# A change to a kernel

A Trainium2 kernel in Tile for eight cores. Each change is traced through the code before it is run; then its result is given, and at the end why.

## The inputs

From the reference program:

~~~python
kernel_name = 'mk_decoder_postln_d1_seqx_r4_eae3f8'
~~~

The reference program's inputs, by name, type and shape, before any split over the cores:

~~~text
x: bfloat16 [64, 128, 256]
ctx_768: bfloat16 [64, 128, 192]
L0_attn_time_decay: bfloat16 [256]
L0_attn_time_first: bfloat16 [256]
L0_attn_Wk: bfloat16 [256, 256]
L0_attn_Wv: bfloat16 [256, 256]
L0_attn_Wr: bfloat16 [256, 256]
L0_attn_Wo: bfloat16 [256, 256]
L0_attn_ln_gamma: bfloat16 [256]
L0_attn_ln_beta: bfloat16 [256]
L0_xattn_Wq: bfloat16 [256, 512]
L0_xattn_Wk: bfloat16 [192, 512]
L0_xattn_Wv: bfloat16 [192, 512]
L0_xattn_Wout: bfloat16 [512, 256]
L0_xattn_bout: bfloat16 [256]
L0_ffn_group_centroids: bfloat16 [8, 256]
L0_ffn_expert_centroids: bfloat16 [32, 256]
L0_ffn_bias: bfloat16 [32]
L0_ffn_wg: bfloat16 [32, 256, 512]
L0_ffn_wu: bfloat16 [32, 256, 512]
L0_ffn_wd: bfloat16 [32, 512, 256]
L0_ffn_sg: bfloat16 [256, 512]
L0_ffn_su: bfloat16 [256, 512]
L0_ffn_sd: bfloat16 [512, 256]
~~~

## The kernel

This version passes the check below.

~~~python
import numpy as np
import concourse.bass as bass
import concourse.tile as tile
from concourse import mybir
from concourse.masks import make_identity
F32 = mybir.dt.float32
BF = mybir.dt.bfloat16
I32 = mybir.dt.int32
U32 = mybir.dt.uint32
ALU = mybir.AluOpType
ACT = mybir.ActivationFunctionType
AX = mybir.AxisListType
NT = 8
D = 256
E = 32
CAP = 1280
LCAP = 1024
MAIN = 256
ROW = 132
OOB = 1 << 20
NP, NP3 = 5, 4
ENG = mybir.EngineType
def input_shard_spec():
    return {}
def kernel(tc, ins, outs):
    nc = tc.nc
    out = outs[0]
    pid_sp = nc.sync.partition_id()
    pid_v = nc.vector.partition_id()
    xbuf = nc.dram_tensor("xbuf_rows", [E * LCAP, ROW], F32)
    ybuf = nc.dram_tensor("ybuf_rows", [NT * 128 * 4, D], BF)
    with tc.sbuf_pool(name="const", bufs=1) as cp, \
         tc.sbuf_pool(name="wring", bufs=1) as wp:
        psT_cm = tc.psum_pool(name="psT", bufs=3)
        psT = psT_cm.__enter__()
        psP_cm = tc.psum_pool(name="psP", bufs=1)
        psP = psP_cm.__enter__()
        psM_cm = tc.psum_pool(name="psM", bufs=2)
        psM = psM_cm.__enter__()
        psG_cm = tc.psum_pool(name="psG", bufs=2)
        psG = psG_cm.__enter__()
        wgd = ins["L0_ffn_wg"].rearrange("e (kb p) h -> p e kb h", p=128)
        wud = ins["L0_ffn_wu"].rearrange("e (kb p) h -> p e kb h", p=128)
        wdd = ins["L0_ffn_wd"].rearrange("e (kb p) h -> p e kb h", p=128)
        def load_pair(pool, j):
            nb = {"wring": NP, "wring3": NP3}[pool.name]
            wg = pool.tile([128, 2, 2, 512], BF, name="wg", bufs=nb)
            wu = pool.tile([128, 2, 2, 512], BF, name="wu", bufs=nb)
            wd = pool.tile([128, 2, 4, D], BF, name="wd", bufs=nb)
            nc.sync.dma_start(out=wg[:], in_=wgd[:, 2 * j:2 * j + 2])
            nc.sync.dma_start(out=wu[:], in_=wud[:, 2 * j:2 * j + 2])
            nc.sync.dma_start(out=wd[:], in_=wdd[:, 2 * j:2 * j + 2])
            return wg, wu, wd
        wpairs = []
        with tc.sbuf_pool(name='pha1', bufs=1, side="right") as ap, tc.sbuf_pool(name='pha2', bufs=3, side="right") as sp:
            a1_cm = tc.sbuf_pool(name='pha3', bufs=1)
            a1 = a1_cm.__enter__()
            x_sb = a1.tile([128, NT, D], BF, name="x_sb")
            xv = ins["x"].rearrange("(i c) t d -> c t i d", c=8)
            for h in range(2):
                nc.sync.dma_start(out=x_sb[:, 4 * h:4 * h + 4, :], in_=xv[bass.ds(pid_sp, 1), :, 4 * h:4 * h + 4, :])
            vraw = a1.tile([8, 128], BF, name="vraw")
            for q, k in enumerate(("time_decay", "time_first", "ln_gamma", "ln_beta")):
                nc.scalar.dma_start(out=vraw[2 * q:2 * q + 2, :], in_=ins["L0_attn_" + k].rearrange("(db p) -> db p", p=128))
            watt = {}
            for n in ("Wk", "Wv", "Wr", "Wo"):
                watt[n] = a1.tile([128, 2, D], BF, name="raw" + n)
                nc.scalar.dma_start(out=watt[n][:], in_=ins["L0_attn_" + n].rearrange("(db p) c -> p db c", p=128))
            ctx_sb = a1.tile([128, NT, 192], BF, name="ctx_sb")
            cv = ins["ctx_768"].rearrange("(i c) t d -> c t i d", c=8)
            nc.sync.dma_start(out=ctx_sb[:], in_=cv[bass.ds(pid_sp, 1)])
            wq = a1.tile([128, 2, 512], BF, name="wq")
            nc.sync.dma_start(out=wq[:], in_=ins["L0_xattn_Wq"].rearrange("(kb p) h -> p kb h", p=128))
            wkx = a1.tile([128, 2, 512], BF, name="wkx")
            wvx = a1.tile([128, 2, 512], BF, name="wvx")
            for t, n in ((wkx, "L0_xattn_Wk"), (wvx, "L0_xattn_Wv")):
                nc.sync.dma_start(out=t[:, 0, :], in_=ins[n][0:128, :])
                nc.sync.dma_start(out=t[0:64, 1, :], in_=ins[n][128:192, :])
            wout = ap.tile([128, 4, D], BF, name="wout")
            nc.sync.dma_start(out=wout[:], in_=ins["L0_xattn_Wout"].rearrange("(kb p) h -> p kb h", p=128))
            bout = ap.tile([1, D], BF, name="bout")
            nc.sync.dma_start(out=bout[:], in_=ins["L0_xattn_bout"].rearrange("(o d) -> o d", o=1))
            cen = a1.tile([40, D], BF, name="cen")
            nc.sync.dma_start(out=cen[0:8, :], in_=ins["L0_ffn_group_centroids"][:, :])
            nc.sync.dma_start(out=cen[8:40, :], in_=ins["L0_ffn_expert_centroids"][:, :])
            ebias_b = ap.tile([128, E], BF, name="ebias_b")
            nc.sync.dma_start(out=ebias_b[:], in_=ins["L0_ffn_bias"].rearrange("(o d) -> o d", o=1).to_broadcast([128, E]))
            sg = cp.tile([128, 2, 512], BF, name="sg")
            su = cp.tile([128, 2, 512], BF, name="su")
            sd = cp.tile([128, 4, D], BF, name="sd")
            nc.sync.dma_start(out=sg[:], in_=ins["L0_ffn_sg"].rearrange("(kb p) h -> p kb h", p=128))
            nc.sync.dma_start(out=su[:], in_=ins["L0_ffn_su"].rearrange("(kb p) h -> p kb h", p=128))
            nc.sync.dma_start(out=sd[:], in_=ins["L0_ffn_sd"].rearrange("(kb p) h -> p kb h", p=128))
            nhalf = cp.tile([128, 8], F32, name="nhalf")
            nc.vector.memset(nhalf[:], -0.5)
            identb = cp.tile([128, 128], BF, name="identb")
            make_identity(nc, identb[:])
            identf = ap.tile([128, 128], F32, name="identf")
            make_identity(nc, identf[:])
            ut = ap.tile([128, 128], BF, name="ut")
            nc.gpsimd.memset(ut[:], 1.0)
            nc.gpsimd.affine_select(out=ut[:], in_=ut[:], compare_op=ALU.is_gt, fill=0.0, base=0,
                                    pattern=[[1, 128]], channel_multiplier=-1)
            ones128 = ap.tile([128, 128], BF, name="ones128")
            nc.vector.memset(ones128[:], 1.0)
            ebase = ap.tile([1, E], BF, name="ebase")
            nc.gpsimd.iota(ebase[:], pattern=[[LCAP, E]], base=0, channel_multiplier=0, allow_small_or_imprecise_dtypes=True)
            eidx = ap.tile([128, E], F32, name="eidx")
            nc.gpsimd.iota(eidx[:], pattern=[[1, E]], base=0, channel_multiplier=0, allow_small_or_imprecise_dtypes=True)
            dest = ap.tile([128, NT, 4], F32, name="dest")
            nc.gpsimd.iota(dest[:], pattern=[[512, NT], [1, 4]], base=0, channel_multiplier=4, allow_small_or_imprecise_dtypes=True)
            rowid = ap.tile([128, 8], F32, name="rowid")
            nc.gpsimd.iota(rowid[:], pattern=[[128, 8]], base=0, channel_multiplier=1, allow_small_or_imprecise_dtypes=True)
            zrow = a1.tile([128, 264], F32, name="zrow")
            nc.vector.memset(zrow[:], 0.0)
            ebias = ap.tile([128, E], F32, name="ebias")
            nc.gpsimd.tensor_copy(ebias[:], ebias_b[:])
            vps = psG.tile([128, 8], BF, name="gg")
            nc.tensor.transpose(vps[:], vraw[:], identb[0:8, 0:8])
            vf = a1.tile([128, 8], F32, name="vf")
            nc.scalar.copy(vf[:], vps[:])
            gamf, betf = vf[:, 4:6], vf[:, 6:8]
            sgv = a1.tile([128, 4], F32, name="sgv")
            nc.scalar.activation(sgv[:], vf[:, 0:4], ACT.Tanh, scale=0.5)
            tdf, tfh = sgv[:, 0:2], sgv[:, 2:4]
            nc.vector.tensor_scalar(tdf, tdf, 0.5, 0.5, ALU.mult, ALU.add)
            nc.vector.tensor_scalar(tfh, tfh, 0.25, 0.25, ALU.mult, ALU.add)
            epsv = cp.tile([128, 2], F32, name="epsv")
            nc.vector.memset(epsv[:, 0:1], 1e-5)
            nc.vector.memset(epsv[:, 1:2], 1e-37)
            selh = ap.tile([8, 8, 128], BF, name="selh")
            nc.vector.memset(selh[:], 0.0)
            nc.gpsimd.affine_select(out=selh[:], in_=selh[:], compare_op=ALU.not_equal, fill=1.0, base=0,
                                    pattern=[[-1, 8], [0, 128]], channel_multiplier=1)
            zcol = a1.tile([128, 1], F32, name="zcol")
            nc.vector.memset(zcol[:], 0.0)
            Ed = a1.tile([128, 2, 128], F32, name="Ed")
            Fd = a1.tile([128, 2, 128], F32, name="Fd")
            for db in range(2):
                nc.vector.tensor_tensor_scan(Ed[:, db, :], tdf[:, db:db + 1].to_broadcast([128, 128]), zcol[:].to_broadcast([128, 128]), 0.5, ALU.mult, ALU.add)
                nc.vector.tensor_scalar(Fd[:, db, :], Ed[:, db, :], -1.0, tfh[:, db:db + 1], ALU.mult, ALU.add)
            reset = a1.tile([128, 4, 128], F32, name="reset")
            nc.vector.memset(reset[:], 1.0)
            nc.vector.memset(reset[:, :, 0:1], 0.0)
            yz = ybuf[:, :].rearrange("(q p r) d -> q p (r d)", p=128, r=8)
            xz = xbuf[:, :].rearrange("(e q p r) w -> q p e (r w)", e=E, p=128, q=LCAP // MAIN)
            for e in range(0, E, 4):
                nc.sync.dma_start(out=xz[0][:, e:e + 4], in_=zrow[:].unsqueeze(1).to_broadcast([128, 4, 264]))
            for q in range(4):
                nc.sync.dma_start(out=yz[q].rearrange("p (r d) -> p r d", r=4), in_=zrow[:, 0:256].bitcast(BF).unsqueeze(1).to_broadcast([128, 4, 512]))
            for j in range(NP):
                wpairs.append(load_pair(wp if j < 2 * NP + NP3 else wp3, j))
            wT = {}
            for n in ("Wk", "Wv", "Wr", "Wo"):
                wT[n] = a1.tile([128, 2, D], BF, name=n + "T")
                pt = psG.tile([128, 2, D], BF, name="gg")
                for cb in range(2):
                    for db in range(2):
                        nc.tensor.transpose(pt[:, cb, db * 128:(db + 1) * 128], watt[n][:, db, cb * 128:(cb + 1) * 128], identb[:])
                nc.any.tensor_copy(wT[n][:], pt[:])
            cenf = a1.tile([40, D], F32, name="cenf")
            cjunk = a1.tile([40, D], BF, name="cjunk")
            css = a1.tile([40, 1], F32, name="css")
            nc.vector.tensor_copy(cenf[:], cen[:])
            nc.scalar.activation(cjunk[:], cenf[:], ACT.Square, accum_out=css[:])
            nc.vector.tensor_scalar(css[:], css[:], 1e-24, None, ALU.max)
            nc.gpsimd.tensor_tensor(css[:], css[:], nhalf[0:40, 0:1], ALU.pow)
            nc.vector.tensor_scalar(cenf[:], cenf[:], css[:], None, ALU.mult)
            cT = ap.tile([128, 2, 40], F32, name="cT")
            pc = psG.tile([128, 2, 40], F32, name="gg")
            for cb in range(2):
                nc.tensor.transpose(pc[:, cb, :], cenf[:, cb * 128:(cb + 1) * 128], identf[0:40, 0:40])
            nc.vector.tensor_copy(cT[:], pc[:])
            x1 = cp.tile([128, NT, D], F32, name="x1")
            x2 = cp.tile([128, NT, D], F32, name="x2")
            x2Tb = cp.tile([128, 2, NT * 128], BF, name="x2Tb")
            v_all = ap.tile([128, NT, 8, 64], BF, name="v_all")
            selacc = ap.tile([128, NT + 1, E], BF, name="selacc")
            nc.vector.memset(selacc[:, 0, :], 0.0)
            cnt_sb = ap.tile([128, NT], F32, name="cnt_sb")
            nc.vector.memset(cnt_sb[:], 0.0)
            scatters = []
            def ln_stats(src, n, tag):
                st = sp.tile([128, n, 6], F32, name=tag + "st")
                mv = sp.tile([128, n, 2], F32, name=tag + "mv")
                for j in range(n):
                    nc.vector.bn_stats(st[:, j, :], src[j])
                    nc.vector.bn_aggr(mv[:, j, :], st[:, j, :])
                rs = sp.tile([128, n], F32, name=tag + "rs")
                nc.vector.tensor_scalar(rs[:], mv[:, :, 1], 1e-5, None, ALU.add)
                nc.gpsimd.tensor_tensor(rs[:], rs[:], nhalf[:, 0:n], ALU.pow)
                return mv, rs
            def stage1(g):
                tl = (2 * g, 2 * g + 1)
                pool, tag = (psT, "tt") if g == 1 else (psG, "gg")
                xn = a1.tile([128, 2, D], BF, name="xn", bufs=2)
                mv, rs = ln_stats([x_sb[:, i, :] for i in tl], 2, "l1")
                if g == 0:
                    for j, i in enumerate(tl):
                        nc.vector.tensor_scalar(xn[:, j, :], x_sb[:, i, :], mv[:, j, 0:1], rs[:, j:j + 1], ALU.subtract, ALU.mult)
                else:
                    nb1 = sp.tile([128, 2], F32, name="l1nb")
                    nc.vector.scalar_tensor_tensor(nb1[:], mv[:, :, 0], -1.0, rs[:], ALU.mult, ALU.mult)
                    for j, i in enumerate(tl):
                        nc.scalar.activation(xn[:, j, :], x_sb[:, i, :], ACT.Identity, scale=rs[:, j:j + 1], bias=nb1[:, j:j + 1])
                xnT = a1.tile([128, 2, 256], BF, name="xnT", bufs=2)
                pt = pool.tile([128, 2, 256], BF, name=tag)
                for cb in range(2):
                    for j in range(2):
                        nc.tensor.transpose(pt[:, cb, j * 128:(j + 1) * 128], xn[:, j, cb * 128:(cb + 1) * 128], identb[:])
                    nc.scalar.activation(xnT[:, cb, :], pt[:, cb, :], ACT.Identity, scale=gamf[:, cb:cb + 1], bias=betf[:, cb:cb + 1])
                ps = {}
                for n in ("Wk", "Wv", "Wr"):
                    ps[n] = pool.tile([128, 2, 256], F32, name=tag)
                    for db in range(2):
                        for cb in range(2):
                            nc.tensor.matmul(ps[n][:, db, :], wT[n][:, cb, db * 128:(db + 1) * 128], xnT[:, cb, :], start=cb == 0, stop=cb == 1)
                    if n == "Wk":
                        ksb = a1.tile([128, 512], F32, name="ksb", bufs=2)
                        nc.scalar.copy(ksb[:], ps[n][:].rearrange("p a b -> p (a b)"))
                    if n == "Wv":
                        kv = a1.tile([128, 512], F32, name="kv", bufs=2)
                        nc.vector.tensor_tensor(kv[:], ksb[:], ps[n][:].rearrange("p a b -> p (a b)"), ALU.mult)
                th = a1.tile([128, 512], BF, name="th", bufs=2)
                nc.scalar.activation(th[:], ps["Wr"][:].rearrange("p a b -> p (a b)"), ACT.Tanh, scale=0.5)
                def seg(t):
                    return t[:].rearrange("p (a j b) -> p a j b", a=2, j=2)
                def rows2(t):
                    return t[:].unsqueeze(2).to_broadcast([128, 2, 2, 128])
                nc.vector.tensor_tensor(seg(ksb), seg(kv), rows2(Ed), ALU.mult)
                nc.gpsimd.tensor_tensor(seg(kv), seg(kv), rows2(Fd), ALU.mult)
                S = a1.tile([128, 512], F32, name="S", bufs=2)
                nc.vector.tensor_tensor_scan(S[:], reset[:].rearrange("p a b -> p (a b)"), ksb[:], 0.0, ALU.mult, ALU.add)
                eng = nc.vector if g < 2 else nc.gpsimd
                eng.tensor_tensor(S[:], S[:], kv[:], ALU.add)
                oT = a1.tile([128, 2, 256], BF, name="oT", bufs=2)
                nc.vector.scalar_tensor_tensor(oT[:].rearrange("p a b -> p (a b)"), th[:], 1.0, S[:], ALU.add, ALU.mult)
                pa = pool.tile([128, 2, D], F32, name=tag)
                for j in range(2):
                    for cb in range(2):
                        nc.tensor.matmul(pa[:, j, :], oT[:, cb, j * 128:(j + 1) * 128], wT["Wo"][:, cb, :], start=cb == 0, stop=cb == 1)
                nc.vector.tensor_tensor(x1[:, 2 * g:2 * g + 2, :], pa[:], x_sb[:, 2 * g:2 * g + 2, :], ALU.add)
                mv, rs = ln_stats([x1[:, i, :] for i in tl], 2, "l2")
                nb = sp.tile([128, 2], F32, name="l2nb")
                nc.vector.scalar_tensor_tensor(nb[:], mv[:, :, 0], -1.0, rs[:], ALU.mult, ALU.mult)
                x1b = a1.tile([128, 2, D], BF, name="x1b", bufs=2)
                for j, i in enumerate(tl):
                    nc.scalar.activation(x1b[:, j, :], x1[:, i, :], ACT.Identity, scale=rs[:, j:j + 1], bias=nb[:, j:j + 1])
                return x1b, rs
            def proj_kv(g):
                tl = (2 * g, 2 * g + 1)
                pool, tag = (psM, "sc") if g < 2 else (psG, "gg")
                cxT = a1.tile([128, 2, 256], BF, name="cxT", bufs=2)
                pt = pool.tile([128, 2, 256], BF, name=tag)
                for j, i in enumerate(tl):
                    nc.tensor.transpose(pt[:, 0, j * 128:(j + 1) * 128], ctx_sb[:, i, 0:128], identb[:])
                    nc.tensor.transpose(pt[0:64, 1, j * 128:(j + 1) * 128], ctx_sb[:, i, 128:192], identb[:])
                nc.scalar.copy(cxT[:, 0, :], pt[:, 0, :])
                nc.scalar.copy(cxT[0:64, 1, :], pt[0:64, 1, :])
                kT = sp.tile([128, 4, 256], BF, name="kT")
                for h2 in range(2):
                    pk = pool.tile([128, 2, 256], F32, name=tag)
                    for q in range(2):
                        hb = 2 * h2 + q
                        nc.tensor.matmul(pk[:, q, :], wkx[:, 0, hb * 128:(hb + 1) * 128], cxT[:, 0, :], start=True, stop=False)
                        nc.tensor.matmul(pk[:, q, :], wkx[0:64, 1, hb * 128:(hb + 1) * 128], cxT[0:64, 1, :], start=False, stop=True)
                    nc.scalar.copy(kT[:, 2 * h2:2 * h2 + 2, :], pk[:])
                for j, i in enumerate(tl):
                    js = slice(j * 128, (j + 1) * 128)
                    pv = pool.tile([128, 512], F32, name=tag)
                    nc.tensor.matmul(pv[:], cxT[:, 0, js], wvx[:, 0, :], start=True, stop=False)
                    nc.tensor.matmul(pv[:], cxT[0:64, 1, js], wvx[0:64, 1, :], start=False, stop=True)
                    nc.scalar.copy(v_all[:, i], pv[:].rearrange("p (h d) -> p h d", h=8))
                return kT
            def proj_q(g, x1b):
                pool, tag = (psT, "tt") if g == 1 else (psG, "gg")
                x1T = a1.tile([128, 2, 256], BF, name="x1T", bufs=2)
                pt = pool.tile([128, 2, 256], BF, name=tag)
                for cb in range(2):
                    for j in range(2):
                        nc.tensor.transpose(pt[:, cb, j * 128:(j + 1) * 128], x1b[:, j, cb * 128:(cb + 1) * 128], identb[:])
                nc.scalar.copy(x1T[:], pt[:])
                qT = sp.tile([128, 4, 256], BF, name="qT")
                for h2 in range(2):
                    pq = pool.tile([128, 2, 256], F32, name=tag)
                    for q in range(2):
                        hb = 2 * h2 + q
                        for cb in range(2):
                            nc.tensor.matmul(pq[:, q, :], wq[:, cb, hb * 128:(hb + 1) * 128], x1T[:, cb, :], start=cb == 0, stop=cb == 1)
                    nc.scalar.mul(qT[:, 2 * h2:2 * h2 + 2, :], pq[:], 0.125)
                return qT
            T = {}
            def maxima(i, kT, qT, rs1):
                js = slice((i % 2) * 128, (i % 2 + 1) * 128)
                tt = psT.tile([128, 512], F32, name="tt")
                T[i] = dict(js=js, kT=kT, qT=qT, rs1=rs1[:, i % 2:i % 2 + 1], tt=tt)
                nmx = sp.tile([128, 2, 4], BF, name="nmx")
                for par in range(2):
                    s = psM.tile([128, 4, 128], F32, name="sc")
                    for hh in range(4):
                        r = slice(64 * par, 64 * par + 64)
                        nc.tensor.matmul(s[:, hh, :], qT[r, hh, js], kT[r, hh, js], start=True, stop=True)
                    nc.vector.tensor_reduce(nmx[:, par, :], s[:], AX.X, ALU.max, negate=True)
                pm = tt[:].bitcast(BF)[0:8, 0:128]
                nc.tensor.transpose(pm, nmx[:].rearrange("p a b -> p (a b)"), identb[:])
                nmT = sp.tile([8, 128], BF, name="nmT")
                nc.vector.tensor_copy(nmT[:], pm)
                T[i]["nmT"] = nmT
            def expo(i):
                t = T[i]
                js, kT, qT = t["js"], t["kT"], t["qT"]
                pT = sp.tile([128, 2, 4, 128], BF, name="pT", bufs=2)
                for par in range(2):
                    s = psM.tile([128, 4, 128], F32, name="sc")
                    for hh in range(4):
                        r = slice(64 * par, 64 * par + 64)
                        nc.tensor.matmul(s[:, hh, :], kT[r, hh, js], qT[r, hh, js], start=True, stop=False)
                        nc.tensor.matmul(s[:, hh, :], selh[:, par * 4 + hh, :], t["nmT"][:], start=False, stop=True)
                    nc.scalar.activation(pT[:, par], s[:], ACT.Exp)
                t["pT"] = pT
            def values_ln(i):
                t = T[i]
                tt, pT = t["tt"], t["pT"]
                ob = sp.tile([128, 8, 64], BF, name="ob", bufs=2)
                rl = sp.tile([128, 8], F32, name="rl")
                po = psP.tile([128, 8, 64], F32, name="po")
                for h in range(8):
                    nc.tensor.matmul(po[:, h, :], pT[:, h % 2, h // 2, :], v_all[:, i, h, :], start=True, stop=True)
                    nc.tensor.matmul(tt[:, 64 + h:65 + h], pT[:, h % 2, h // 2, :], ones128[:, 0:1], start=True, stop=True)
                nc.vector.reciprocal(rl[:], tt[:, 64:72])
                nc.vector.tensor_tensor(ob[:], po[:], rl[:].unsqueeze(2).to_broadcast([128, 8, 64]), ALU.mult)
                pt = tt[:].bitcast(BF)[:, 144:656]
                obf = ob[:].rearrange("p h d -> p (h d)")
                for hb in range(4):
                    nc.tensor.transpose(pt[:, hb * 128:(hb + 1) * 128], obf[:, hb * 128:(hb + 1) * 128], identb[:])
                aT = sp.tile([128, 4, 128], BF, name="aT", bufs=2)
                nc.scalar.copy(aT[:].rearrange("p a b -> p (a b)"), pt)
                pa = psP.tile([128, D], F32, name="po")
                nc.tensor.matmul(pa[:], ones128[0:1, :], bout[:], start=True, stop=False)
                for hb in range(4):
                    nc.tensor.matmul(pa[:], aT[:, hb, :], wout[:, hb, :], start=False, stop=hb == 3)
                x2p = sp.tile([128, D], F32, name="x2p", bufs=2)
                nc.vector.scalar_tensor_tensor(x2p[:], x1[:, i, :], t["rs1"], pa[:], ALU.mult, ALU.add)
                st = sp.tile([128, 6], F32, name="l3st")
                mv = sp.tile([128, 2], F32, name="l3mv")
                nc.vector.bn_stats(st[:], x2p[:])
                nc.vector.bn_aggr(mv[:], st[:])
                vp = sp.tile([128, 2], F32, name="vp")
                nc.vector.tensor_tensor(vp[:], mv[:, 1:2].to_broadcast([128, 2]), epsv[:], ALU.add)
                rp = sp.tile([128, 2], F32, name="rp")
                nc.gpsimd.tensor_tensor(rp[:], vp[:], nhalf[:, 0:2], ALU.pow)
                nb = sp.tile([128, 1], F32, name="l3nb")
                nc.vector.scalar_tensor_tensor(nb[:], mv[:, 0:1], -1.0, rp[:, 0:1], ALU.mult, ALU.mult)
                nc.scalar.activation(x2[:, i, :], x2p[:], ACT.Identity, scale=rp[:, 0:1], bias=nb[:])
                rows = sp.tile([128, 4, ROW], F32, name="rows")
                rb = rows[:].rearrange("p k w -> p (k w)").bitcast(BF).rearrange("p (k w) -> p k w", k=4)
                nc.scalar.activation(rb[:, :, 0:D], x2p[:].unsqueeze(1).to_broadcast([128, 4, D]), ACT.Identity, scale=rp[:, 0:1], bias=nb[:])
                rinv = sp.tile([128, 1], F32, name="rinv")
                nc.vector.scalar_tensor_tensor(rinv[:], vp[:, 0:1], rp[:, 0:1], rp[:, 1:2], ALU.mult, ALU.mult)
                nc.vector.tensor_scalar(rinv[:], rinv[:], 1.0 / 16.0, 1e12, ALU.mult, ALU.min)
                px = tt[:, 72:328].rearrange("p (a b) -> p a b", a=2)
                for cb in range(2):
                    nc.tensor.transpose(px[:, cb, :], x2[:, i, cb * 128:(cb + 1) * 128], identf[:])
                xTf = sp.tile([128, 2, 128], F32, name="xTf", bufs=2)
                nc.scalar.copy(xTf[:], px)
                nc.scalar.copy(x2Tb[:, :, i * 128:(i + 1) * 128], px)
                pr = tt[:, 328:368]
                for cb in range(2):
                    nc.tensor.matmul(pr, xTf[:, cb, :], cT[:, cb, :], start=cb == 0, stop=cb == 1)
                t.update(rows=rows, rinv=rinv)
            def route(i):
                t = T[i]
                tt, rows = t["tt"], t["rows"]
                gsc = tt[:, 328:368]
                g8 = sp.tile([128, 8], F32, name="g8")
                nc.vector.max(g8[:], gsc[:, 0:8])
                gpen = sp.tile([128, 8], F32, name="gpen")
                nc.vector.tensor_scalar(gpen[:], gsc[:, 0:8], g8[:, 3:4], -1e9, ALU.is_lt, ALU.mult)
                es = sp.tile([128, E], F32, name="es")
                nc.vector.scalar_tensor_tensor(es[:], gsc[:, 8:40], t["rinv"][:], ebias[:], ALU.mult, ALU.add)
                nc.vector.tensor_tensor(es[:].rearrange("p (g e) -> p g e", g=8), es[:].rearrange("p (g e) -> p g e", g=8),
                                        gpen[:].unsqueeze(2).to_broadcast([128, 8, 4]), ALU.add)
                t8 = sp.tile([128, 8], F32, name="t8")
                nc.vector.max(t8[:], es[:])
                i8 = sp.tile([128, 8], U32, name="i8")
                nc.vector.max_index(i8[:], t8[:], es[:])
                nt0 = sp.tile([128, 1], F32, name="nt0")
                nc.vector.tensor_scalar(nt0[:], t8[:, 0:1], -1.0, None, ALU.mult)
                ge = sp.tile([128, 4], F32, name="ge")
                gs = sp.tile([128, 1], F32, name="gs")
                nc.scalar.activation(ge[:], t8[:, 0:4], ACT.Exp, bias=nt0[:], accum_out=gs[:])
                nc.vector.reciprocal(gs[:], gs[:])
                f8 = sp.tile([128, 4], F32, name="f8")
                nc.vector.tensor_copy(f8[:], i8[:, 0:4])
                oh = sp.tile([128, 4, E], F32, name="oh", bufs=2)
                nc.vector.tensor_tensor(oh[:], eidx[:].unsqueeze(1).to_broadcast([128, 4, E]),
                                        f8[:].unsqueeze(2).to_broadcast([128, 4, E]), ALU.is_equal)
                sel = sp.tile([128, E], BF, name="sel")
                with nc.allow_low_precision("counts of 0 or 1"):
                    nc.vector.tensor_reduce(sel[:], oh[:].rearrange("p k e -> p e k"), AX.X, ALU.add)
                nc.vector.tensor_tensor(selacc[:, i + 1, :], selacc[:, i, :], sel[:], ALU.add)
                pp = tt[:, 368:400]
                nc.tensor.matmul(pp, ones128[0:1, :], ebase[:], start=True, stop=False)
                nc.tensor.matmul(pp, ut[:], sel[:], start=False, stop=False)
                nc.tensor.matmul(pp, ones128[:], selacc[:, i, :], start=False, stop=True)
                pcn = tt[0:32, 400:401]
                nc.tensor.matmul(pcn, sel[:], ones128[:, 0:1], start=True, stop=True)
                nc.vector.tensor_copy(cnt_sb[0:32, i:i + 1], pcn)
                nc.vector.tensor_tensor(oh[:], oh[:], pp.unsqueeze(1).to_broadcast([128, 4, E]), ALU.mult)
                slf = sp.tile([128, 4], F32, name="slf")
                nc.vector.tensor_reduce(slf[:], oh[:], AX.X, ALU.add)
                sli = sp.tile([128, 4], I32, name="sli")
                nc.vector.tensor_copy(sli[:], slf[:])
                nc.scalar.copy(rows[:, :, 128], dest[:, i, :])
                nc.scalar.mul(rows[:, :, 129], ge[:], gs[:])
                nc.vector.memset(rows[:, :, 130:132], 0.0)
                for k in range(4):
                    s = nc.gpsimd.indirect_dma_start(
                        out=xbuf[:, :], out_offset=bass.IndirectOffsetOnAxis(ap=sli[:, k:k + 1], axis=0),
                        in_=rows[:, k, :], in_offset=None)
                    for o in scatters:
                        tc.declare_no_dep(s.ins, o.ins, reason="routed rows never share a slot")
                    scatters.append(s)
            def shared_ffn(g):
                hT = sp.tile([128, 4, 512], BF, name="shT", bufs=1)
                for hb in range(4):
                    pg = psG.tile([128, 512], F32, name="gg")
                    pu = psG.tile([128, 512], F32, name="gg")
                    for kb in range(2):
                        nc.tensor.matmul(pg[:], sg[:, kb, hb * 128:(hb + 1) * 128], x2Tb[:, kb, g * 512:(g + 1) * 512], start=kb == 0, stop=kb == 1)
                    for kb in range(2):
                        nc.tensor.matmul(pu[:], su[:, kb, hb * 128:(hb + 1) * 128], x2Tb[:, kb, g * 512:(g + 1) * 512], start=kb == 0, stop=kb == 1)
                    sl = sp.tile([128, 512], BF, name="silu", bufs=2)
                    nc.scalar.activation(sl[:], pg[:], ACT.Tanh, scale=0.5)
                    gu = sp.tile([128, 512], F32, name="gu", bufs=1)
                    nc.vector.scalar_tensor_tensor(gu[:], sl[:], 1.0, pg[:], ALU.add, ALU.mult)
                    nc.vector.tensor_tensor(hT[:, hb, :], gu[:], pu[:], ALU.mult)
                for j in range(4):
                    i = 4 * g + j
                    py = psG.tile([128, D], F32, name="gg")
                    for hb in range(4):
                        nc.tensor.matmul(py[:], hT[:, hb, j * 128:(j + 1) * 128], sd[:, hb, :], start=hb == 0, stop=hb == 3)
                    nc.vector.scalar_tensor_tensor(xs[:, i, :], py[:], 0.5, x2[:, i, :], ALU.mult, ALU.add)
            xs = x1
            G = {}
            def group(g):
                x1b, rs = stage1(g)
                qT = proj_q(g, x1b)
                G[g] = (proj_kv(g), qT, rs)
            group(0)
            group(1)
            for i in range(-1, NT):
                if i >= 0:
                    values_ln(i)
                if i == -1:
                    maxima(0, *G[0])
                if i + 1 < NT:
                    expo(i + 1)
                if i + 2 < NT:
                    maxima(i + 2, *G[(i + 2) // 2])
                if i >= 0:
                    route(i)
                if i in (-1, 1):
                    group({-1: 2, 1: 3}[i])
                if i == 1:
                    a1_cm.__exit__(None, None, None)
                    wp3_cm = tc.sbuf_pool(name='wring3', bufs=1)
                    wp3 = wp3_cm.__enter__()
                    for j in range(NP, NP + NP3):
                        wpairs.append(load_pair(wp3, j))
            shared_ffn(0)
            shared_ffn(1)
            cnt_all = ap.tile([128, 8, NT], F32, name="cnt_all")
            with tc.collective(replica_groups=[list(range(8))], shared_outs=[cnt_all[:]], sems=1) as cc:
                (recv,) = cc.sems
                cc.remote_dma_broadcast_einops(cnt_all[:], cnt_sb[:], remote_sem=recv, repeat="R p f -> S p R f")
                cc.wait_inc(recv, 16, acquire=[cnt_all[:]])
            cn = ap.tile([32, NT, 8], F32, name="cn")
            nc.vector.tensor_copy(cn[:], cnt_all[0:32].rearrange("p c i -> p i c"))
            pre = ap.tile([32, 64], F32, name="pre")
            one32 = ap.tile([32, 128], F32, name="one32")
            nc.vector.memset(one32[:], 1.0)
            cnf = cn[:].rearrange("p i c -> p (i c)")
            nc.vector.tensor_tensor_scan(pre[:], one32[:, 0:64], cnf, 0.0, ALU.mult, ALU.add)
            lo = ap.tile([32, 64], F32, name="lo")
            nc.vector.tensor_tensor(lo[:], pre[:], cnf, ALU.subtract)
            nc.vector.tensor_scalar(lo[:], lo[:], float(CAP), None, ALU.min)
            kept = ap.tile([32, 8, NT], F32, name="kept")
            nc.vector.scalar_tensor_tensor(kept[:].rearrange("p c i -> p i c"), pre[:].rearrange("p (i c) -> p i c", c=8), float(CAP),
                                           lo[:].rearrange("p (i c) -> p i c", c=8), ALU.min, ALU.subtract)
            nk = ap.tile([32, 1], F32, name="nk")
            nc.vector.tensor_reduce(nk[:], kept[:, bass.ds(pid_v, 1), :], AX.XY, ALU.add)
            nkb = ap.tile([32, 128], F32, name="nkb")
            nc.vector.tensor_scalar(nkb[:], one32[:], nk[:], None, ALU.mult)
            pn = psG.tile([128, E], F32, name="gg")
            nc.tensor.matmul(pn[:], nkb[:], identf[0:32, 0:32], start=True, stop=True)
            nbc = ap.tile([128, E], F32, name="nbc")
            nc.vector.tensor_copy(nbc[:], pn[:])
            pen = cp.tile([128, E, 8], F32, name="pen")
            nc.vector.tensor_tensor(pen[:], rowid[:].unsqueeze(1).to_broadcast([128, E, 8]),
                                    nbc[:].unsqueeze(2).to_broadcast([128, E, 8]), ALU.is_ge)
            nf = ap.tile([128, 2, E], F32, name="nf")
            nc.vector.tensor_scalar(nf[:, 0, :], nbc[:], 1.0, float(MAIN), ALU.max, ALU.min)
            nc.vector.tensor_scalar(nf[:, 1, :], nbc[:], 128.0, float(D - 1), ALU.is_gt, ALU.mult)
            nc.vector.tensor_scalar(nf[:, 1, :], nf[:, 1, :], 1.0, None, ALU.add)
            nint = cp.tile([128, 2, E], I32, name="nint")
            nc.vector.tensor_copy(nint[:], nf[:])
            mxf = cp.tile([128, 1], F32, name="mxf")
            nc.vector.tensor_reduce(mxf[:], nbc[:], AX.X, ALU.max)
        with tc.sbuf_pool(name='phc', side="right", bufs=2) as sp, tc.sbuf_pool(name='phc1', side="right", bufs=1) as lp:
            psG_cm.__exit__(None, None, None)
            psM_cm.__exit__(None, None, None)
            psP_cm.__exit__(None, None, None)
            psT_cm.__exit__(None, None, None)
            psT_cm = tc.psum_pool(name="psX", bufs=2)
            psT = psT_cm.__enter__()
            psR_cm = tc.psum_pool(name="psY", bufs=2)
            psR = psR_cm.__enter__()
            psG_cm = tc.psum_pool(name="psE", bufs=2)
            psG = psG_cm.__enter__()
            psU_cm = tc.psum_pool(name="psU", bufs=1)
            psU = psU_cm.__enter__()
            pus = []
            for h2 in range(2):
                pus.append(psU.tile([128, 2, MAIN], F32, name="pu%d" % h2))
                nc.vector.memset(pus[h2][:], 0.0)
            yscat = []
            hTs, sls, ysbs = [], [], []
            for q in range(3):
                hTs.append(lp.tile([128, 4, MAIN], BF, name="hT%d" % q))
                nc.gpsimd.memset(hTs[q][:], 0.0)
                sls.append([])
                for h2 in range(2):
                    sls[q].append(lp.tile([128, 2, MAIN], BF, name="sl%d%d" % (q, h2)))
                    nc.gpsimd.memset(sls[q][h2][:], 0.0)
            for q in range(12):
                ysbs.append(lp.tile([128, 2, D], BF, name="ysb%d" % q))
                nc.gpsimd.memset(ysbs[q][:, 1, :], 0.0)
            def load_counts(et, w, h):
                return nc.values_load_multi_w_load_instructions(
                    nint[0:1, w, 16 * h:16 * h + 16], engines=[et], min_val=1, max_val=MAIN,
                    skip_runtime_bounds_check_because="clamped on the vector engine")[1]
            def set_shapes(eng, base, vals, two):
                regs = [eng.shape_register(base + q) for q in range(4)]
                eng.move_shape(regs, [[(1, v), (MAIN, 2) if two else (1, 1), (1, 1), (1, 1)] for v in vals])
            def sr(eng, e, w):
                return eng.shape_register(e if eng is nc.vector else 16 * w + e % 16)
            def scatter_rows(src, idx):
                s = nc.gpsimd.indirect_dma_start(
                    out=ybuf[:, :], out_offset=bass.IndirectOffsetOnAxis(ap=idx, axis=0),
                    in_=src, in_offset=None, bounds_check=NT * 512 - 1, oob_is_err=False)
                for o in yscat:
                    tc.declare_no_dep(s.ins, o.ins, reason="rows never share a destination")
                yscat.append(s)
            def load_rows(b):
                xr = sp.tile([128, 4, 2, ROW], F32, name="xr", bufs=6)
                for c in range(2):
                    nc.sync.dma_start(out=xr[:, :, c, :], in_=xrv[4 * b:4 * b + 4, c * 128:c * 128 + 128, :].rearrange("e p w -> p e w"))
                return xr
            def dests(b, xr):
                di = sp.tile([128, 4, 2], I32, name="di", bufs=8)
                nc.vector.scalar_tensor_tensor(di[:], pen[:, 4 * b:4 * b + 4, 0:2], float(OOB), xr[:, :, :, 128], ALU.mult, ALU.add)
                return di
            def rows_T(e, xr):
                pt = psT.tile([128, 2, MAIN], BF, name="tr")
                xb = xr.rearrange("p c w -> p (c w)").bitcast(BF).rearrange("p (c w) -> p c w", c=2)
                for c in range(2):
                    for kb in range(2):
                        nc.tensor.transpose(pt[:, kb, c * 128:(c + 1) * 128], xb[:, c, kb * 128:(kb + 1) * 128], identb[:])
                xT = sp.tile([128, 2, MAIN], BF, name="xT", bufs=3)
                vr = sr(nc.vector, e, 0)
                nc.vector.tensor_copy(xT[:].shape_from_register(vr), pt[:].shape_from_register(vr))
                return xT
            def gate_up(e, xT, wg, wu):
                hT = hTs[e % 3]
                tr, ar = sr(nc.tensor, e, 0), sr(nc.scalar, e, 0)
                for h2 in range(2):
                    pg = psG.tile([128, 2, MAIN], F32, name="gg")
                    pu = pus[h2]
                    for p_, w_ in ((pg, wg), (pu, wu)):
                        for q in range(2):
                            hb = 2 * h2 + q
                            for kb in range(2):
                                nc.tensor.matmul(p_[:, q, :].shape_from_register(tr), w_[:, kb, hb * 128:(hb + 1) * 128],
                                                 xT[:, kb, :].shape_from_register(tr), start=kb == 0, stop=kb == 1)
                    sl = sls[e % 3][h2]
                    nc.scalar.activation(sl[:].shape_from_register(ar), pg[:].shape_from_register(ar), ACT.Silu)
                    nc.vector.tensor_tensor(hT[:, 2 * h2:2 * h2 + 2, :], sl[:], pu[:], ALU.mult)
            def down(e, xr, di, wd):
                hT, ysb = hTs[e % 3], ysbs[e % 12]
                py = psR.tile([128, 2, D], F32, name="rt")
                tr, ar = sr(nc.tensor, e, 1), sr(nc.scalar, e, 1)
                for c in range(2):
                    for hb in range(4):
                        o_, w_ = py[:, c, :], wd[:, hb, :]
                        if c == 1:
                            o_, w_ = o_.shape_from_register(tr), w_.shape_from_register(tr)
                        nc.tensor.matmul(o_, hT[:, hb, c * 128:(c + 1) * 128], w_, start=hb == 0, stop=hb == 3)
                for c in range(2):
                    o_, i_ = ysb[:, c, :], py[:, c, :]
                    if c == 1:
                        o_, i_ = o_.shape_from_register(ar), i_.shape_from_register(ar)
                    nc.scalar.activation(o_, i_, ACT.Copy, scale=xr[:, c, 129:130])
                    scatter_rows(ysb[:, c, :], di[:, c:c + 1])
            def expert_rows(xr, wg, wu, wd, pen_ap, nck):
                n = nck * 128
                pt = psT.tile([128, 2, n], BF, name="tr")
                xb = xr[:].rearrange("p c w -> p (c w)").bitcast(BF).rearrange("p (c w) -> p c w", c=nck)
                for c in range(nck):
                    for kb in range(2):
                        nc.tensor.transpose(pt[:, kb, c * 128:(c + 1) * 128], xb[:, c, kb * 128:(kb + 1) * 128], identb[:])
                xT = sp.tile([128, 2, n], BF, name="fxT")
                nc.vector.tensor_copy(xT[:], pt[:])
                hT = sp.tile([128, 4, n], BF, name="fhT")
                for h2 in range(2):
                    pg = psG.tile([128, 2, n], F32, name="gg")
                    pu = psG.tile([128, 2, n], F32, name="gg")
                    for p_, w_ in ((pg, wg), (pu, wu)):
                        for q in range(2):
                            hb = 2 * h2 + q
                            for kb in range(2):
                                nc.tensor.matmul(p_[:, q, :], w_[:, kb, hb * 128:(hb + 1) * 128], xT[:, kb, :], start=kb == 0, stop=kb == 1)
                    sl = sp.tile([128, 2, n], BF, name="fsilu")
                    nc.scalar.activation(sl[:], pg[:], ACT.Silu)
                    nc.vector.tensor_tensor(hT[:, 2 * h2:2 * h2 + 2, :], sl[:], pu[:], ALU.mult)
                rfx = xr
                di = sp.tile([128, nck], I32, name="fdi")
                nc.vector.scalar_tensor_tensor(di[:], pen_ap, float(OOB), rfx[:, :, 128], ALU.mult, ALU.add)
                for c in range(nck):
                    py = psR.tile([128, D], F32, name="rt")
                    for hb in range(4):
                        nc.tensor.matmul(py[:], hT[:, hb, c * 128:(c + 1) * 128], wd[:, hb, :], start=hb == 0, stop=hb == 3)
                    ysb = sp.tile([128, D], BF, name="fysb")
                    nc.scalar.activation(ysb[:], py[:], ACT.Copy, scale=rfx[:, c, 129:130])
                    scatter_rows(ysb[:], di[:, c:c + 1])
            xrv = xbuf[:, :].rearrange("(e r) w -> e r w", e=E)
            xrs = [load_rows(b) for b in range(6)]
            nc.scalar.preload_act_table(ACT.Silu)
            later = {}
            for eng, et, nw in ((nc.tensor, ENG.PE, 2), (nc.vector, ENG.DVE, 1), (nc.scalar, ENG.Activation, 2)):
                for h in range(2):
                    for w in range(nw):
                        v = load_counts(et, w, h)
                        for b in range(4):
                            if h == 0 or nw == 1:
                                set_shapes(eng, 16 * (w + (h if nw == 1 else 0)) + 4 * b, v[4 * b:4 * b + 4], w == 0 and et != ENG.PE)
                            else:
                                later[et, w, b] = v[4 * b:4 * b + 4]
            dis = [dests(0, xrs[0])]
            xts = {0: rows_T(0, xrs[0][:, 0]), 1: rows_T(1, xrs[0][:, 1])}
            with tc.manual_schedule(engines={ENG.PE}):
                for e in range(E + 1):
                    if e < E:
                        if e in (4, 8):
                            xrs.append(load_rows(e // 4 + 5))
                        if e >= 16 and e % 4 == 0:
                            for eng, et in ((nc.tensor, ENG.PE), (nc.scalar, ENG.Activation)):
                                set_shapes(eng, e - 16, later[et, 0, (e - 16) // 4], et != ENG.PE)
                        w = wpairs[e // 2]
                        gate_up(e, xts[e], w[0][:, e % 2], w[1][:, e % 2])
                    if e + 2 < E:
                        if (e + 2) % 4 == 0:
                            dis.append(dests((e + 2) // 4, xrs[(e + 2) // 4]))
                        xts[e + 2] = rows_T(e + 2, xrs[(e + 2) // 4][:, (e + 2) % 4])
                    if e >= 1:
                        d = e - 1
                        if d >= 16 and d % 4 == 0:
                            for eng, et in ((nc.tensor, ENG.PE), (nc.scalar, ENG.Activation)):
                                set_shapes(eng, d, later[et, 1, (d - 16) // 4], False)
                        down(d, xrs[d // 4][:, d % 4], dis[d // 4][:, d % 4], wpairs[d // 2][2][:, d % 2])
                        if d % 2 == 1 and d // 2 + NP + NP3 < E // 2:
                            j = d // 2 + NP + NP3
                            wpairs.append(load_pair(wp if j < 2 * NP + NP3 else wp3, j))
            mxi = lp.tile([128, 1], I32, name="mxi")
            nc.vector.scalar_tensor_tensor(mxi[:], ysbs[(E - 1) % 12][:, 0, 0:1], 0.0, mxf[:], ALU.mult, ALU.add)
            mx = nc.values_load(mxi[0:1, 0:1], min_val=0, max_val=LCAP)
            with tc.If(mx > MAIN):
                with tc.For_i(0, E, 1) as ei:
                    wg = sp.tile([128, 2, 512], BF, name="fwg", bufs=1)
                    wu = sp.tile([128, 2, 512], BF, name="fwu", bufs=1)
                    wd = sp.tile([128, 4, D], BF, name="fwd", bufs=1)
                    nc.sync.dma_start(out=wg[:], in_=wgd[:, bass.ds(ei, 1)].rearrange("p o k h -> p (o k) h"))
                    nc.sync.dma_start(out=wu[:], in_=wud[:, bass.ds(ei, 1)].rearrange("p o k h -> p (o k) h"))
                    nc.sync.dma_start(out=wd[:], in_=wdd[:, bass.ds(ei, 1)].rearrange("p o k h -> p (o k) h"))
                    penf = sp.tile([128, 8], F32, name="penf", bufs=1)
                    nc.vector.tensor_copy(penf[:], pen[:, bass.ds(ei, 1), :].rearrange("p o c -> p (o c)"))
                    for c in range(MAIN // 128, LCAP // 128):
                        xr = sp.tile([128, 1, ROW], F32, name="fxr", bufs=1)
                        nc.sync.dma_start(out=xr[:, 0, :], in_=xbuf[bass.ds(ei * LCAP + c * 128, 128), :])
                        expert_rows(xr, wg, wu, wd, penf[:, c:c + 1], 1)
            yv = ybuf[:, :].rearrange("(i p k) d -> i p (k d)", p=128, k=4)
            wp3_cm.__exit__(None, None, None)
            tp_cm = tc.sbuf_pool(name='tail', bufs=1)
            tp = tp_cm.__enter__()
            NPC = 4
            PT = NT // NPC
            fins = [tp.tile([128, PT, D], BF, name="fin%d" % q) for q in range(NPC)]
            everys = [tp.tile([128, 8, PT, D], BF, name="every%d" % q) for q in range(NPC)]
            ov = out.rearrange("(q i r) t d -> q t r i d", r=8, i=PT)
            with tc.collective(replica_groups=[list(range(8))], shared_outs=[t[:] for t in everys], sems=NPC) as cc:
                for q in range(NPC):
                    tl = [PT * q + j for j in range(PT)]
                    pf = psG.tile([128, PT, D], F32, name="gg")
                    for j, i in enumerate(tl):
                        yb = tp.tile([128, 4, D], BF, name="yb", bufs=4)
                        nc.sync.dma_start(out=yb[:].rearrange("p k d -> p (k d)"), in_=yv[i])
                        for k in range(4):
                            nc.tensor.matmul(pf[:, j, :], identb[:], yb[:, k, :], start=k == 0, stop=k == 3)
                    nc.vector.tensor_tensor(xs[:, PT * q:PT * q + PT, :], pf[:], xs[:, PT * q:PT * q + PT, :], ALU.add)
                    mv, rs = ln_stats([xs[:, i, :] for i in tl], PT, "l4")
                    for j, i in enumerate(tl):
                        nc.vector.tensor_scalar(fins[q][:, j, :], xs[:, i, :], mv[:, j, 0:1], rs[:, j:j + 1], ALU.subtract, ALU.mult)
                    cc.remote_dma_broadcast_einops(everys[q][:].rearrange("p r i d -> p r (i d)"), fins[q][:].rearrange("p i d -> p (i d)"),
                                                   remote_sem=cc.sems[q], repeat="R p f -> S p R f")
                for q in range(NPC):
                    cc.wait_inc(cc.sems[q], 16, acquire=[everys[q][:]])
                    for j in range(PT):
                        eng = nc.sync if j % 2 == 0 else nc.scalar
                        eng.dma_start(out=ov[q][:, :, j], in_=everys[q][:, :, j])
            tp_cm.__exit__(None, None, None)
            psU_cm.__exit__(None, None, None)
            psG_cm.__exit__(None, None, None)
            psR_cm.__exit__(None, None, None)
            psT_cm.__exit__(None, None, None)
~~~

## The check

Each version is built for the chip and then run in the instruction-level simulator with its race detector on. The run must end, and the outputs must be finite and agree with the reference within bounds. A version can fail by a data race, a semaphore race, a deadlock, NaN or inf, wrong values, a read of memory that it has not written, or a refusal by the build. The simulator fills memory that was never written with NaN and refuses most reads of bytes that still belong to an earlier tile. Tile gives a tile its slot at its first write; tiles of one tag take their slots in the order in which the code first writes them, while other ready work may be reordered; a deadlock over slots is found when the kernel is built.

## Change 1, to the kernel above

~~~diff
--- before.py
+++ after.py
@@ -3,6 +3,7 @@
 import concourse.tile as tile
 from concourse import mybir
 from concourse.masks import make_identity
+from concourse.libnrt import ArmIdentity, get_dma_mask_from_physical
 F32 = mybir.dt.float32
 BF = mybir.dt.bfloat16
 I32 = mybir.dt.int32
@@ -710,10 +711,19 @@
                     mv, rs = ln_stats([xs[:, i, :] for i in tl], PT, "l4")
                     for j, i in enumerate(tl):
                         nc.vector.tensor_scalar(fins[q][:, j, :], xs[:, i, :], mv[:, j, 0:1], rs[:, j:j + 1], ALU.subtract, ALU.mult)
-                    cc.remote_dma_broadcast_einops(everys[q][:].rearrange("p r i d -> p r (i d)"), fins[q][:].rearrange("p i d -> p (i d)"),
-                                                   remote_sem=cc.sems[q], repeat="R p f -> S p R f")
+                for arm in tc.SwitchCoreId([ENG.Pool], n=128):
+                    core = {ArmIdentity(k, n=128).logical: k for k in range(arm - arm % 8, arm - arm % 8 + 8)}
+                    me = arm.logical % 8
+                    dst = core[arm.logical - me]
+                    for q in range(NPC):
+                        cc.remote_dma(everys[q][:, me], fins[q][:], remote_sem=cc.sems[q],
+                                      pid=ArmIdentity(dst, n=128).pa.pnc, routing_id=arm.pa.rid,
+                                      dma_engine_mask=get_dma_mask_from_physical(int(arm), dst))
+                    if me == 0:
+                        inc = sum(get_dma_mask_from_physical(k, dst).bit_count() for k in core.values())
+                        for q in range(NPC):
+                            cc.wait_inc(cc.sems[q], inc, acquire=[everys[q][:]])
                 for q in range(NPC):
-                    cc.wait_inc(cc.sems[q], 16, acquire=[everys[q][:]])
                     for j in range(PT):
                         eng = nc.sync if j % 2 == 0 else nc.scalar
                         eng.dma_start(out=ov[q][:, :, j], in_=everys[q][:, :, j])
~~~

### Trace

1. The diff, in order.
 - Import hunk: adds `ArmIdentity` and `get_dma_mask_from_physical`. No buffer is touched.
 - Send hunk: removes the per-`q` `cc.remote_dma_broadcast_einops` from `fins[q]` into `everys[q]` on `cc.sems[q]`. After the `q` loop it adds a `tc.SwitchCoreId([ENG.Pool], n=128)` whose arms each issue four `cc.remote_dma` into `everys[q][:, me]`.
 - Wait hunk: removes `cc.wait_inc(cc.sems[q], 16, ...)`, which ran on every core. It adds `cc.wait_inc(cc.sems[q], inc, ...)` under `if me == 0`. The output DMAs from `everys[q]` to `ov[q]` are unchanged.

2. Arm arithmetic.
 - Arm 0: the range is 0..7. If its logical number is 0, then `me` = 0 and `dst = core[0]`.
 - An arm of logical number 5: `me` = 5, `dst = core[5 - 5]`, again logical 0 of the group.
 - Last group, physical 120..127: for logical 127, `me` = 7 and the destination is logical 120.
 - The dictionary needs the eight physical numbers of a group to hold its eight logical numbers, or `core[...]` raises a KeyError. The body of `ArmIdentity` is not printed. A permutation inside a chip fits the code, and nothing printed contradicts it.

3. Shapes. `fins[q]` is [128, 2, 256] BF, 1024 bytes per partition. `everys[q]` is [128, 8, 2, 256], and `everys[q][:, me]` is [128, 2, 256], the same 1024 bytes. For `me` = 0 the offset is 0, for 3 it is 3072, for 7 it is 7168, which ends at 8192, the tile's end. Both sides are SBUF and BF, so there is no cast and no PSUM. The eight senders' slices are disjoint. The slot order matches `ov`, whose `r=8` is the core index, as in `xv` with `c=8` and `pid_sp`. Core 0's placement is consistent.

4. Does the new threshold count what arrives at core 0? The old wait was 16. The new `inc` sums `bit_count()` of the mask for each of the eight `k` toward `dst`, and each sender passes the mask of the same function with `int(arm)` and `dst`. Sender and receiver therefore use the same eight terms. If each route's mask had two bits the sum would be 16, matching the old constant, but the masks are not printed. Only the full count means that all data landed. The wait asks for the whole sum on each of the four separate semaphores, so no two values of `q` share a count. This holds provided each engine in a mask adds one, which the printed lines do not show.

5. Can the sends run before `fins[q]` is complete? `nc.vector.tensor_scalar(fins[q][:, j, :], ...)` writes it for `j` = 0, 1. Each `cc.remote_dma` names `fins[q][:]` as source, so the read is a tracked dependency on those Vector writes. All four sends now follow all four pieces in program order, costing overlap only. The Pool arm contains sends and waits and no Vector work, so core 0's wait does not hold back its own sends: they are issued ahead of it in the same arm. Cores 1..7 send with no wait on core 0's completion. No cycle appears in these lines. The entry handshake of `tc.collective` is not printed, and `shared_outs` still names all four tiles.

6. What does core 0 read? Its Pool arm waits with `acquire=[everys[q][:]]` before `eng.dma_start(out=ov[q][:, :, j], in_=everys[q][:, :, j])`. The reads come from Sync for `j` = 0 and Scalar for `j` = 1, both naming the acquired tile. All 8 slices of each of the four tiles have a writer. Core 0's data path closes.

7. What does core 3 read? Writers of `everys[q]` on core 3, under that name: the old broadcast from each of the eight cores is removed. Every new `remote_dma` has `pid` of `dst`, which is logical 0. Core 3's own send also goes to core 0, at `everys[q][:, 3]` there. There is no memset and no local copy. Thus no instruction on any core writes core 3's `everys[0]` through `everys[3]`. The same holds for cores 1, 2 and 4 to 7.

8. Are the reads on those cores guarded by `me == 0`? The loop `for q in range(NPC): for j in range(PT): eng = ... eng.dma_start(out=ov[q][:, :, j], in_=everys[q][:, :, j])` stands outside the `for arm` block. It runs on all eight cores: 4 × 2 = 8 DMAs each. On core 3 the first, `q` = 0 and `j` = 0, reads columns of `everys[0]` that nothing filled. No arm of core 3 has a wait either, but even a late read finds nothing there.

9. What bytes lie there? `tail` opens right after `wp3_cm.__exit__`. `wring3` held 4 × (4096 + 4096 + 4096) = 49152 bytes per partition. `tail` needs fins 4 × 1024 = 4096, everys 4 × 8192 = 32768 and yb 4 × 2048 = 8192, together 45056. If `tail` begins where `wring3` did, every byte of `everys` lies over expert weight tiles that were written for experts 10 to 17 and later. The read would meet bytes of an earlier tile; should the memory have been refilled, it would meet never-written NaN.

10. Could this be harmless because only core 0's output counts? Each core has its own `out` write in the code, and the old version gave each core the complete result. No printed line limits the output to one core. The memory rule concerns the read itself, so comparison against core 0 alone would not necessarily excuse it. It would matter if stale reads on other cores went unwatched, and that stays open.

11. Weighing. Routing, counts and slices for core 0 look consistent, with the unseen masks as the remaining risk. The main fault is the read in step 8: on seven cores, on every schedule, `everys[q]` is read with no writer, ahead of any comparison of values. The expected failure is a refused read of unwritten or stale SBUF. NaN in those cores' outputs is the second form. A pass would need the other cores' reads and outputs to be ignored.

Verdict before the run: it reads memory that it has not written, or goes out of bounds (chance of passing: 30 in 100).

### Result

The version read memory that it had not written, or went out of bounds.

~~~text
concourse.bass_interp.WorkerFailure: Worker process crashed during simulation: 2 (exit code 1), 3 (exit code 1), 4 (exit code 1), 5 (exit code 1), 6 (exit code 1), 7 (exit code 1)
Worker 2 raised RuntimeError: Attempt to read data for sbuf tensor every0_4611 (id: 558) accessed memory that's potentially conflicting with
- wg_1148 (line 48, id: 217)
- wg_1154 (line 48, id: 220)
(The other workers' errors are in 
~~~

## Trying a fix

Steps 7 to 9 found it. Worker 2's every0_4611 (id 558) is everys[0], unwritten there, and the output DMA reads it over wg_1148 (id 217) and wg_1154 (id 220), line 48. The message is cut. Those reads belong under me == 0, where the data arrives.

~~~diff
--- before.py
+++ after.py
@@ -724,8 +724,6 @@
                         for q in range(NPC):
                             cc.wait_inc(cc.sems[q], inc, acquire=[everys[q][:]])
-                for q in range(NPC):
-                    for j in range(PT):
-                        eng = nc.sync if j % 2 == 0 else nc.scalar
-                        eng.dma_start(out=ov[q][:, :, j], in_=everys[q][:, :, j])
+                            for j in range(PT):
+                                nc.gpsimd.dma_start(out=ov[q][:, :, j], in_=everys[q][:, :, j])
             tp_cm.__exit__(None, None, None)
             psU_cm.__exit__(None, None, None)
~~~

The eight output DMAs now exist only on logical core 0 of each group, after the declared count of each everys[q]. They go through Pool, the only engine named in the switch. The other seven cores read nothing unwritten, but they also leave out unwritten. If the check compares every core's out, it fails with NaN. The unprinted masks and Pool DMAs inside an arm are smaller risks. Chance of passing: 50 in 100.

The patched version passed the check.

The run confirms that the stale read is gone and that the check accepts cores that never write `out`; the patched version was not run on a chip. The patch cures the fault. It gives up the result on seven cores and moves all eight output DMAs to Pool. A switch that also names Sync and Scalar could keep both queues; no run tested this. The move into the arm and the change of engine were not tested apart.

## Why change 1 failed

The deciding rule comes from the check: most reads of bytes that still belong to an earlier tile are refused, an output DMA's among them, whatever becomes of the data read. Before change 1 the broadcast from all eight cores filled `everys[q]` on every core, and the output reads waited for its count of 16. The missing wait on the other cores is no cause, since after the join reads wait for the largest count announced in any arm.

On a chip core 0 would receive the same data and the others would copy stale weights to `out`; by the code only the checker objects (not run).

The trace in hindsight. The verdict before the run was right. Steps 7 and 8 decided it.

Step 6 is false in "Its Pool arm waits": `cc.wait_inc` by default executes nothing, and the Sync and Scalar reads of the acquired tiles carry the wait. The same error is in step 1, where the old wait "ran on every core", and in step 5, whose Pool arm executes nothing for `cc.wait_inc`; its sends are free of that wait for that reason, not because of their order. Step 8 suggests that core 3's reads wait for nothing, but the join gives them the padded count.

Step 9's sums hold: 49152 and 45056 bytes. Its overlay rested on an assumed placement; the message confirms `wg` tiles under the first `every` tile, without naming their pool. Step 11 says seven cores, which holds by the code; the printed list of crashed workers names six, 2 to 7.

The doubt in step 10 is settled: the stale read is refused, yet the patched version passes with `out` written on logical core 0 alone. Steps 2 and 4 rested on unprinted functions; the patched version keeps those lines.

To carry over. When a broadcast is narrowed to one receiving core, list for every other core the reads of the destination tile that remain outside the arms. Name a writer for each, or move the read into the receiver's arm.
